# A change to a kernel

A Trainium2 kernel in Tile. Each change is traced through the code before it is run; then its result is given, and at the end why.

## The inputs

From the reference program:

~~~python
kernel_name = 'mk_conv_attn_hybrid_d4_conv_nhwc96_6cbbf9'
~~~

The reference program's inputs, by name, type and shape:

~~~text
x: float32 [4, 64, 64, 96]
L0_conv_W_in: float32 [384, 96]
L0_conv_conv_w: float32 [192, 192, 3, 3]
L0_conv_conv_b: float32 [192]
L0_conv_x_proj_w: float32 [38, 192]
L0_conv_dt_proj_w: float32 [192, 6]
L0_conv_dt_proj_b: float32 [192]
L0_conv_A_logs: float32 [192, 16]
L0_conv_Ds: float32 [192]
L0_conv_W_out: float32 [96, 192]
L1_conv_dw_kernel: float32 [3, 3, 1, 96]
L1_conv_dw_bias: float32 [96]
L1_conv_pw_kernel: float32 [1, 1, 96, 96]
L1_conv_pw_bias: float32 [96]
L1_conv_gamma: float32 [96]
L1_conv_beta: float32 [96]
L1_conv_moving_mean: float32 [96]
L1_conv_moving_var: float32 [96]
L2_attn_Wqkv: float32 [96, 288]
L2_attn_bqkv: float32 [288]
L2_attn_Wff: float32 [96, 96]
L2_attn_bff: float32 [96]
L2_ffn_W1: float32 [384, 96]
L2_ffn_b1: float32 [384]
L2_ffn_W2: float32 [96, 384]
L2_ffn_b2: float32 [96]
L3_attn_w1: float32 [192, 96]
L3_attn_bn1_gamma: float32 [192]
L3_attn_bn1_beta: float32 [192]
L3_attn_bn1_mean: float32 [192]
L3_attn_bn1_var: float32 [192]
L3_attn_r: float32 [192, 192]
L3_attn_i: float32 [192, 192]
L3_attn_rb: float32 [192]
L3_attn_ib: float32 [192]
L3_attn_w2: float32 [96, 192]
L3_attn_bn2_gamma: float32 [96]
L3_attn_bn2_beta: float32 [96]
L3_attn_bn2_mean: float32 [96]
L3_attn_bn2_var: float32 [96]
L3_ffn_W1: float32 [384, 96]
L3_ffn_b1: float32 [384]
L3_ffn_W2: float32 [96, 384]
L3_ffn_b2: float32 [96]
~~~

## The kernel

This version passes the check below.

~~~python
from contextlib import ExitStack
import numpy as np
import concourse.bass as bass
import concourse.tile as tile
from concourse import mybir
from concourse._compat import with_exitstack
F32 = mybir.dt.float32
F16 = mybir.dt.float16
F8 = mybir.dt.float8e5
AF = mybir.ActivationFunctionType
ALU = mybir.AluOpType
PSUM = bass.MemoryType.PSUM
DRAM = bass.MemoryType.DRAM
NB = 4
HW = 64
L = HW * HW
C = 96
DI = 192
NS = 16
NG = DI // 8
RK = 6
BLK = 512
NBLK = L // BLK
RPB = BLK // HW
HID = 384
N1 = 64
def conv_taps():
    return [(1, 1)] + [(y, x) for y in range(3) for x in range(3) if (y, x) != (1, 1)]
def tap_window(ky, kx, r0):
    dy, dx = ky - 1, kx - 1
    ra, rb = max(0, -dy - r0), min(RPB, HW - dy - r0)
    ca, cb = max(0, -dx), min(HW, HW - dx)
    return dy, dx, ra, rb, ca, cb
CH = 1024
NCH = L // CH
@with_exitstack
def layer0(ctx: ExitStack, tc: tile.TileContext, a: dict, x1):
    nc = tc.nc
    cp = ctx.enter_context(tc.tile_pool(name="a_const", bufs=1))
    big = ctx.enter_context(tc.tile_pool(name="a_big", bufs=1))
    wk = ctx.enter_context(tc.tile_pool(name="a_work", bufs=1))
    dr = ctx.enter_context(tc.tile_pool(name="a_dram", bufs=1, space=DRAM))
    ps = ctx.enter_context(tc.tile_pool(name="a_psum", bufs=1, space=PSUM))
    def const(name, shape, src):
        t = cp.tile(shape, F32, tag=name, name=name)
        nc.sync.dma_start(t, src)
        return t
    gavg = const("gavg", [C, C], a["gavg"])
    w_in = const("w_in", [C, 2 * DI], a["w_inT"])
    conv_w = const("conv_w", [C, 2, 9, DI], a["convT"])
    conv_b = const("conv_b", [C, 2], a["conv_b"])
    xproj = const("xproj", [C, 2, RK + 2 * NS], a["xprojT"])
    dt_w = const("dt_w", [RK, DI], a["dt_wT"])
    dt_b = const("dt_b", [C, 2], a["dt_b"])
    w_out = const("w_out", [C, 2, C], a["w_outT"])
    red = const("red", [128, 32], a["red"])
    d4 = const("d4", [C, 2], a["ds"])
    nega = const("nega", [128, NG], a["a_logs"])
    nc.vector.tensor_scalar(d4, d4, 4.0, None, ALU.mult)
    nc.scalar.activation(nega, nega, AF.Exp)
    one = cp.tile([C, 2], F32, tag="one", name="one")
    nc.vector.memset(one[:, 0:1], 1.0)
    nc.vector.memset(one[:, 1:2], -1.0)
    nc.vector.tensor_scalar(nega, nega, -1.0, None, ALU.mult)
    def dram(name, shape):
        return [dr.tile(shape, F32, tag=f"{name}{b}", name=f"{name}{b}") for b in range(NB)]
    delta_s = [dram("delta_s", [DI, L]), dram("deltaT_s", [DI, L])]
    du_s = [dram("du_s", [DI, L]), dram("duT_s", [DI, L])]
    bc_s = [dram("bc_s", [2 * NS, L]), dram("bcT_s", [2 * NS, L])]
    y_s = [dram("y_s", [DI, L]), dram("yT_s", [DI, L])]
    y2_s = dram("y2_s", [DI, L])
    ud_s = dram("ud_s", [DI, L])
    sz_s = dram("sz_s", [DI, L])
    def k2(name, shape=(C, BLK)):
        return wk.tile(list(shape), F32, tag="k2", name=name, bufs=11)
    def k10(name):
        return wk.tile([C, RPB + 2, HW], F32, tag="k10", name=name, bufs=2)
    def pre_psum(name, rows=C, cols=BLK):
        t = ps.tile([128, BLK], F32, tag="pre", name=name, bufs=3)
        return t[:rows, :cols]
    ordered = [False]
    def natural_exp():
        ins = nc.scalar.preload_act_table_set("natural_log_exp_and_others")
        if not ordered[0]:
            tc.keep_in_program_order(ins)
    def turn(src, dst):
        n = src.shape[0]
        yield "short"
        t = wk.tile([C, L], F32, tag="turn", name="turn")
        nc.sync.dma_start(t[:n, :], src)
        for q in range(NCH):
            yield "short"
            o = wk.tile([C, CH], F32, tag="turned", name="turned", bufs=2)
            w = CH // HW
            nc.scalar.copy(
                o[:n, :].rearrange("p (w h) -> p w h", h=HW),
                t[:n, :].rearrange("p (h w) -> p w h", w=HW)[:, q * w : (q + 1) * w, :],
            )
            nc.scalar.dma_start(dst[:, q * CH : (q + 1) * CH], o[:n, :])
    def pre(b):
        x = a["xT"][:, b * L : (b + 1) * L]
        stats = wk.tile([C, NBLK, 6], F32, tag="stats", name="stats")
        for i in range(0, NBLK, 2):
            yield "short"
            for k in (i, i + 1):
                xs = k2("xs")
                nc.sync.dma_start(xs, x[:, k * BLK : (k + 1) * BLK])
                nc.vector.bn_stats(stats[:, k, :], xs)
        yield "short"
        mv = wk.tile([C, 2], F32, tag="mv", name="mv")
        nc.vector.bn_aggr(mv, stats.rearrange("p a b -> p (a b)"))
        gn = wk.tile([C, 4], F32, tag="gn", name="gn", bufs=2)
        pm = pre_psum("pm", C, 1)
        nc.tensor.matmul(pm, lhsT=gavg, rhs=mv[:, 0:1], start=True, stop=True)
        yield "short"
        nc.vector.tensor_copy(gn[:, 2:3], pm)
        nc.vector.tensor_tensor(gn[:, 3:4], mv[:, 0:1], gn[:, 2:3], ALU.subtract)
        nc.vector.tensor_tensor(gn[:, 3:4], gn[:, 3:4], gn[:, 3:4], ALU.mult)
        nc.vector.tensor_tensor(gn[:, 3:4], gn[:, 3:4], mv[:, 1:2], ALU.add)
        pv = pre_psum("pv", C, 1)
        nc.tensor.matmul(pv, lhsT=gavg, rhs=gn[:, 3:4], start=True, stop=True)
        yield "short"
        nc.vector.tensor_scalar(gn[:, 3:4], pv, 1e-5, None, ALU.add)
        yield "long"
        nc.scalar.activation(gn[:, 3:4], gn[:, 3:4], AF.Sqrt)
        natural_exp()
        yield "short"
        nc.vector.reciprocal(gn[:, 0:1], gn[:, 3:4])
        nc.vector.tensor_tensor(gn[:, 1:2], gn[:, 2:3], gn[:, 0:1], ALU.mult)
        nc.vector.tensor_scalar(gn[:, 1:2], gn[:, 1:2], -1.0, None, ALU.mult)
        def rows_of(i):
            r0 = RPB * i
            return r0, max(r0 - 1, 0), min(r0 + RPB + 1, HW)
        def load_x(i):
            _, lo, hi = rows_of(i)
            xb = k10("xb")
            nc.sync.dma_start(
                xb[:, : hi - lo, :], x[:, lo * HW : hi * HW].rearrange("p (r w) -> p r w", w=HW)
            )
            return xb
        nxt = load_x(0)
        late = []
        for i in range(NBLK):
            r0, lo, hi = rows_of(i)
            n = hi - lo
            cols = slice(i * BLK, (i + 1) * BLK)
            def store(dst, src):
                late.append((dst, src))
            def flush():
                for dst, src in late:
                    nc.sync.dma_start(dst, src)
                late.clear()
            yield "short"
            flush()
            xb = nxt
            nc.scalar.activation(
                xb[:, :n, :], xb[:, :n, :], AF.Identity, scale=gn[:, 0:1], bias=gn[:, 1:2]
            )
            if i + 1 < NBLK:
                nxt = load_x(i + 1)
            xp = wk.tile([C, 2, RPB + 2, HW], F32, tag="xp", name="xp")
            parts = ((0, 5), (5, n))
            def project(c):
                ps_ = []
                for ra, rb in parts:
                    p = pre_psum("p_xp", C, (rb - ra) * HW)
                    nc.tensor.matmul(
                        p, lhsT=w_in[:, c * C : (c + 1) * C], rhs=xb[:, ra:rb, :],
                        start=True, stop=True,
                    )
                    ps_.append(p)
                return ps_
            def projected(c, ps_):
                for (ra, rb), p in zip(parts, ps_):
                    nc.scalar.copy(xp[:, c, ra:rb, :], p.rearrange("p (r w) -> p r w", w=HW))
            p0 = project(0)
            yield "short"
            projected(0, p0)
            p1 = project(1)
            yield "short"
            projected(1, p1)
            u = wk.tile([C, 2, BLK], F32, tag="u", name="u", bufs=2)
            def conv(oc):
                p = pre_psum("p_conv")
                pr = p.rearrange("p (r w) -> p r w", w=HW)
                todo = [(t, kc) for t in conv_taps() for kc in range(2)]
                for k, ((ky, kx), kc) in enumerate(todo):
                    dy, dx, ra, rb, ca, cb = tap_window(ky, kx, r0)
                    at = r0 + dy - lo
                    nc.tensor.matmul(
                        pr[:, ra:rb, ca:cb],
                        lhsT=conv_w[:, kc, ky * 3 + kx, oc * C : (oc + 1) * C],
                        rhs=xp[:, kc, at + ra : at + rb, ca + dx : cb + dx],
                        start=(k == 0), stop=(k == len(todo) - 1),
                    )
                return p
            def gate(c):
                p = pre_psum("p_z")
                nc.tensor.matmul(
                    p, lhsT=w_in[:, DI + c * C : DI + (c + 1) * C],
                    rhs=xb[:, r0 - lo : r0 - lo + RPB, :], start=True, stop=True,
                )
                return p
            pc = [conv(0)]
            yield "short"
            pc.append(conv(1))
            yield "short"
            pz = [gate(0)]
            yield "long"
            nc.scalar.activation(u[:, 0, :], pc[0], AF.Silu, bias=conv_b[:, 0:1])
            pz.append(gate(1))
            nc.scalar.activation(u[:, 1, :], pc[1], AF.Silu, bias=conv_b[:, 1:2])
            for c in range(2):
                sz = k2("sz")
                nc.scalar.activation(sz, pz[c], AF.Silu)
                nc.scalar.dma_start(sz_s[b][c * C : (c + 1) * C, cols], sz)
            natural_exp()
            yield "short"
            for c in range(2):
                ud = k2("ud")
                nc.scalar.mul(ud, u[:, c, :], d4[:, c : c + 1])
                nc.scalar.dma_start(ud_s[b][c * C : (c + 1) * C, cols], ud)
            px = pre_psum("p_xd", RK + 2 * NS)
            for c in range(2):
                nc.tensor.matmul(
                    px, lhsT=xproj[:, c, :], rhs=u[:, c, :], start=(c == 0), stop=(c == 1)
                )
            yield "short"
            xd = k2("xd", (RK + 2 * NS, BLK))
            nc.scalar.copy(xd, px)
            nc.scalar.dma_start(bc_s[0][b][:, cols], xd[RK : RK + 2 * NS, :])
            def step(c):
                p = pre_psum("p_dt")
                nc.tensor.matmul(
                    p, lhsT=dt_w[:, c * C : (c + 1) * C], rhs=xd[:RK, :], start=True, stop=True
                )
                return p
            def exponentials(c, p):
                e, r = k2("e"), k2("r")
                nc.scalar.activation(e, p, AF.Abs, bias=dt_b[:, c : c + 1])
                nc.scalar.activation(r, p, AF.Relu, bias=dt_b[:, c : c + 1])
                nc.scalar.activation(e, e, AF.Exp, scale=-1.0)
                return e, r
            def logarithms(e):
                w, lg = k2("w"), k2("lg")
                nc.scalar.activation(w, e, AF.Identity, bias=one[:, 0:1])
                nc.scalar.activation(lg, w, AF.Ln)
                nc.scalar.activation(w, w, AF.Identity, bias=one[:, 1:2])
                return w, lg
            def sums(c, e, r, w, lg):
                rows = slice(c * C, (c + 1) * C)
                nc.gpsimd.tensor_tensor(w, w, e, ALU.subtract)
                nc.gpsimd.tensor_tensor(r, r, lg, ALU.add)
                yield "short"
                nc.gpsimd.tensor_tensor(r, r, w, ALU.subtract)
                store(delta_s[0][b][rows, cols], r)
                du = k2("du")
                nc.gpsimd.tensor_tensor(du, r, u[:, c, :], ALU.mult)
                store(du_s[0][b][rows, cols], du)
            pd = step(0)
            yield "short"
            e0, r0_ = exponentials(0, pd)
            pd = step(1)
            yield "short"
            w0, lg0 = logarithms(e0)
            yield "short"
            e1, r1 = exponentials(1, pd)
            for k in sums(0, e0, r0_, w0, lg0):
                yield k
                flush()
                w1, lg1 = logarithms(e1)
            yield "short"
            flush()
            for k in sums(1, e1, r1, w1, lg1):
                yield k
        yield "short"
        flush()
    def turns(b):
        yield from turn(bc_s[0][b], bc_s[1][b])
        for c in range(2):
            rows = slice(c * C, (c + 1) * C)
            yield from turn(delta_s[0][b][rows, :], delta_s[1][b][rows, :])
            yield from turn(du_s[0][b][rows, :], du_s[1][b][rows, :])
    def turn_back(b):
        for c in range(2):
            rows = slice(c * C, (c + 1) * C)
            yield from turn(y_s[1][b][rows, :], y2_s[b][rows, :])
    def post(b):
        def load(i, c):
            rows, cols = slice(c * C, (c + 1) * C), slice(i * BLK, (i + 1) * BLK)
            ts = []
            for name, src in (("y_in", y_s[0]), ("u_in", ud_s), ("y2_in", y2_s), ("sz_in", sz_s)):
                t = k2(name)
                nc.sync.dma_start(t, src[b][rows, cols])
                ts.append(t)
            return ts
        yield "short"
        held = load(0, 0)
        for i in range(NBLK):
            cols = slice(i * BLK, (i + 1) * BLK)
            p = pre_psum("p_out")
            for c in range(2):
                yield "short"
                y, u, y2, sz = held
                if (i, c) != (NBLK - 1, 1):
                    held = load(i + c, 1 - c)
                nc.gpsimd.tensor_tensor(y, y, u, ALU.add)
                nc.gpsimd.tensor_tensor(y, y, y2, ALU.add)
                yield "short"
                nc.gpsimd.tensor_tensor(y, y, sz, ALU.mult)
                nc.tensor.matmul(p, lhsT=w_out[:, c, :], rhs=y, start=(c == 0), stop=(c == 1))
            xr = k2("xr")
            nc.sync.dma_start(xr, a["xT"][:, b * L + i * BLK : b * L + (i + 1) * BLK])
            yield "short"
            nc.vector.tensor_tensor(xr, p, xr, ALU.add)
            nc.scalar.activation(xr, xr, AF.Relu)
            nc.scalar.dma_start(x1[b][:, cols], xr)
    def chunk(q):
        return slice(q * CH, (q + 1) * CH)
    halves = [(b, o) for b in range(NB) for o in ((0, 1) if b < NB - 1 else (1, 0))]
    phases = [(b, g, o) for b, o in halves for g in range(NG)]
    N = len(phases)
    dls, Bs, Ss, reps, pys = {}, {}, {}, {}, {}
    def load_delta(n, q):
        if n < N:
            b, g, o = phases[n]
            t = dls[n, q] = big.tile([128, CH], F32, tag="dl", name="dl", bufs=6)
            nc.sync.dma_start(
                t, delta_s[o][b][g * 8 : g * 8 + 8, chunk(q)].unsqueeze(0).broadcast_to([NS, 8, CH])
            )
    def load_du(n, q):
        if n < N:
            b, g, o = phases[n]
            t = Bs[n, q] = big.tile([128, CH], F32, tag="B", name="B", bufs=8)
            nc.sync.dma_start(
                t, du_s[o][b][g * 8 : g * 8 + 8, chunk(q)].unsqueeze(0).broadcast_to([NS, 8, CH])
            )
    def load_rep(h, k, q):
        if h < len(halves):
            b, o = halves[h]
            t = reps[h, k, q] = big.tile([128, CH], F32, tag=f"rep{k}", name=f"rep{k}", bufs=NCH)
            nc.sync.dma_start(
                t,
                bc_s[o][b][k * NS : (k + 1) * NS, chunk(q)].unsqueeze(1).broadcast_to([NS, 8, CH]),
            )
    def times_b(n, q):
        if n < N:
            nc.gpsimd.tensor_tensor(Bs[n, q], Bs[n, q], reps[n // NG, 0, q], ALU.mult)
    def times_c(n, q):
        if n >= 0:
            nc.gpsimd.tensor_tensor(Ss[n, q], Ss[n, q], reps[n // NG, 1, q], ALU.mult)
    def decay(n, q):
        if n < N:
            pa = ps.tile([128, CH], F32, tag="pa", name="pa", bufs=2)
            g = phases[n][1]
            nc.scalar.activation(pa, dls[n, q], AF.Exp, scale=nega[:, g : g + 1])
            return pa
    def reduce(n, q):
        if n < 0:
            return
        if q % 2 == 1:
            pys[n, q // 2] = ps.tile([128, BLK], F32, tag="py", name="py")
        py = pys[n, q // 2]
        for k in range(2):
            at = 32 * (2 * (q % 2) + k)
            nc.tensor.matmul(
                py[at : at + 32, :], lhsT=red, rhs=Ss[n, q][:, k * BLK : (k + 1) * BLK],
                start=True, stop=True,
            )
    def result(n, half):
        if n < 0:
            return
        b, g, o = phases[n]
        ys = wk.tile([128, BLK], F32, tag="ys", name="ys", bufs=2)
        nc.scalar.copy(ys, pys.pop((n, half)))
        for j in range(4):
            i = 4 * half + j
            nc.scalar.dma_start(
                y_s[o][b][g * 8 : g * 8 + 8, i * BLK : (i + 1) * BLK], ys[32 * j : 32 * j + 8, :]
            )
    aside = []
    first = []
    def piece(long=True):
        while aside:
            if not first:
                first.append(next(aside[0], None))
            if first[0] == "long" and not long:
                return False
            if first.pop() is not None:
                first.append(next(aside[0], None))
                return True
            aside.pop(0)
        return False
    def surroundings(h):
        b, o = halves[h]
        if h % 2 == 0:
            if h == 0:
                yield from turns(0)
            if b > 0:
                yield from turn_back(b - 1)
                yield from post(b - 1)
            if b + 1 < NB:
                yield from pre(b + 1)
                yield from turns(b + 1)
        elif b + 1 == NB:
            yield from turn_back(b)
    for _ in pre(0):
        pass
    for q in range(NCH):
        load_rep(0, 0, q)
        load_du(0, q)
        load_delta(0, q)
        times_b(0, q)
    for q in range(NCH):
        load_rep(0, 1, q)
        load_du(1, q)
    with tc.manual_schedule():
        ordered[0] = True
        pa = decay(0, 0)
        last = {}
        for n in range(N + 1):
            h = n // NG
            end = n == N
            for q in range(NCH):
                if q == 0:
                    load_du(n + 1, 3) if n > 0 else None
                if q < 2:
                    load_delta(n + 1, q)
                if n % NG == 0 and n > 0 and q > 0:
                    load_rep(h, 1, q - 1)
                later = decay(n, q + 1) if q < 3 else decay(n, 2)
                if q == 0:
                    times_c(n - 1, 0)
                times_b(n + 1, q)
                if q == 0:
                    result(n - 1, 1)
                if q < 2:
                    reduce(n - 1, 1 - q)
                if q == 2:
                    result(n - 1, 0)
                if end:
                    continue
                s = Ss[n, q] = big.tile([128, CH], F32, tag="S", name="S", bufs=6)
                nc.vector.tensor_tensor_scan(
                    s, pa, Bs[n, q], Ss[n, q - 1][:, CH - 1 : CH] if q else 0.0, ALU.mult, ALU.add
                )
                if q < 3:
                    pa = later
                last[0] = later
            if end:
                break
            if n % NG == 0 and n > 0:
                load_rep(h, 1, 3)
            if n % NG == 1:
                aside.append(surroundings(h))
            for k, q in enumerate(reversed(range(NCH))):
                if k < 2:
                    load_delta(n + 1, 2 + k)
                if k > 0:
                    load_du(n + 2, k - 1)
                if n % NG == NG - 2:
                    load_rep(h + 1, 0, k)
                if k == 1:
                    pa, later = later, decay(n, 1)
                elif k == 2:
                    pa, later = later, decay(n, 0)
                elif k == 3:
                    pa, later = later, decay(n + 1, 0)
                R = Bs[n, q]
                nc.vector.tensor_tensor_scan(
                    R[:, ::-1], pa[:, ::-1], R[:, ::-1],
                    Bs[n, q + 1][:, 0:1] if k else 0.0, ALU.mult, ALU.add,
                )
                nc.vector.tensor_tensor(Ss[n, q], Ss[n, q], R, ALU.add)
                if k > 0:
                    times_c(n, q + 1)
                if k > 1:
                    reduce(n, q + 2)
                for _ in range(2 if k == 0 else 1):
                    piece(long=k == 0)
            pa = later
        while piece():
            pass
    ordered[0] = False
    for _ in post(NB - 1):
        pass
@with_exitstack
def layers123(ctx: ExitStack, tc: tile.TileContext, a: dict, x1, out):
    nc = tc.nc
    cp = ctx.enter_context(tc.tile_pool(name="b_const", bufs=1))
    big = ctx.enter_context(tc.tile_pool(name="b_big", bufs=2))
    setup = ExitStack()
    tmp = setup.enter_context(tc.tile_pool(name="b_setup", bufs=4))
    ps = ctx.enter_context(tc.tile_pool(name="b_psum", bufs=6, space=PSUM))
    def psum(name, rows=128, cols=BLK, tag="mm", bufs=6):
        return ps.tile([128, BLK], F32, tag=tag, name=name, bufs=bufs)[:rows, :cols]
    turn = [0]
    def evacuate(dst, src, relu=False):
        turn[0] ^= 1
        if turn[0]:
            nc.scalar.activation(dst, src, AF.Relu if relu else AF.Copy)
        elif relu:
            nc.vector.tensor_scalar(dst, src, 0.0, None, ALU.max)
        else:
            nc.vector.tensor_copy(dst, src)
    def const(name, shape, src):
        t = cp.tile(shape, F32, tag=name, name=name)
        nc.sync.dma_start(t, src)
        return t
    def scratch(name, shape):
        return tmp.tile(shape, F32, tag="w_tmp", name=name)
    ident = const("ident", [128, 128], a["ident"])
    mean_w = const("mean_w", [C, C], a["mean_w"])
    head_mask = const("head_mask", [C, C], a["head_mask"])
    dft1 = const("dft1", [128, 2, N1], a["dft1"])
    idft1 = const("idft1", [128, 2, N1], a["idft1"])
    def rsqrt(t, eps):
        nc.vector.tensor_scalar(t, t, eps, None, ALU.add)
        nc.scalar.activation(t, t, AF.Sqrt)
        nc.vector.reciprocal(t, t)
    pw = const("pw", [C, C], a["pw"])
    dw = const("dw", [C, 9], a["dw"])
    l1v = const("l1v", [C, 6], a["l1v"])
    taps = cp.tile([C, 9, C], F32, tag="taps", name="taps")
    for t in range(9):
        nc.vector.tensor_scalar(taps[:, t, :], pw, dw[:, t : t + 1], None, ALU.mult)
    l1s = cp.tile([C, 2], F32, tag="l1s", name="l1s")
    nc.vector.tensor_copy(l1s[:, 0:1], l1v[:, 5:6])
    rsqrt(l1s[:, 0:1], 1e-3)
    nc.vector.tensor_tensor(l1s[:, 0:1], l1s[:, 0:1], l1v[:, 2:3], ALU.mult)
    p = psum("p_dwb", C, 1)
    nc.tensor.matmul(p, lhsT=pw, rhs=l1v[:, 0:1], start=True, stop=True)
    nc.vector.tensor_tensor(l1s[:, 1:2], p, l1v[:, 1:2], ALU.add)
    nc.vector.tensor_tensor(l1s[:, 1:2], l1s[:, 1:2], l1v[:, 4:5], ALU.subtract)
    nc.vector.tensor_tensor(l1s[:, 1:2], l1s[:, 1:2], l1s[:, 0:1], ALU.mult)
    nc.vector.tensor_tensor(l1s[:, 1:2], l1s[:, 1:2], l1v[:, 3:4], ALU.add)
    wk_a = const("wk_a", [C + 1, C], a["wk_a"])
    wv_a = const("wv_a", [C + 1, C], a["wv_a"])
    wqT = const("wqT", [C, C], a["wqT"])
    bq = const("bq", [C, 1], a["bq"])
    wff = const("wff", [C, C], a["wff"])
    bff = const("bff", [C, 1], a["bff"])
    def quantised(name, shape, src):
        t = scratch(name + "_f", shape)
        nc.sync.dma_start(t, src)
        q = cp.tile(shape, F8, tag=name, name=name)
        nc.vector.tensor_copy(q, t, saturate=False)
        return q
    def ffn_weights(n):
        w1 = quantised(f"w1_{n}", [C, HID], a[f"{n}_W1T"])
        w2 = quantised(f"w2_{n}", [128, 3, C], a[f"{n}_W2T"])
        biases = []
        for k, shape in (("b1", [128, 3]), ("b2", [C, 1])):
            q = quantised(f"{k}q_{n}", shape, a[f"{n}_{k}"])
            t = cp.tile(shape, F32, tag=f"{k}_{n}", name=f"{k}_{n}")
            nc.vector.tensor_copy(t, q)
            biases.append(t)
        return w1, w2, *biases
    ffn2 = ffn_weights("L2")
    ffn3 = ffn_weights("L3")
    w1s = cp.tile([C + 1, DI], F32, tag="w1s", name="w1s")
    bn1 = {k: scratch(f"bn1_{k}", [C + 1, DI]) for k in ("gamma", "beta", "mean", "var")}
    for k, t in bn1.items():
        nc.sync.dma_start(t, a[f"bn1_{k}"].broadcast_to([C + 1, DI]))
    nc.sync.dma_start(w1s[0:C, :], a["w1T"])
    rsqrt(bn1["var"], 1e-5)
    nc.vector.tensor_tensor(bn1["gamma"], bn1["gamma"], bn1["var"], ALU.mult)
    nc.vector.tensor_tensor(w1s[0:C, :], w1s[0:C, :], bn1["gamma"][0:C, :], ALU.mult)
    nc.vector.tensor_tensor(bn1["mean"], bn1["mean"], bn1["gamma"], ALU.mult)
    nc.vector.tensor_tensor(bn1["beta"], bn1["beta"], bn1["mean"], ALU.subtract)
    nc.vector.tensor_copy(w1s[C : C + 1, :], bn1["beta"][C : C + 1, :])
    filt = cp.tile([128, DI], F32, tag="filt", name="filt")
    nc.sync.dma_start(filt[0:N1, :], a["rd"].broadcast_to([N1, DI]))
    nc.sync.dma_start(filt[N1:128, :], a["idg"].broadcast_to([N1, DI]))
    imp = cp.tile([128, DI], F32, tag="imp", name="imp")
    nc.vector.memset(imp, 0.0)
    nc.sync.dma_start(imp[0:1, :], a["rb"])
    nc.sync.dma_start(imp[N1 : N1 + 1, :], a["ib"])
    nc.vector.tensor_scalar(imp, imp, float(N1), None, ALU.mult)
    w2a = const("w2a", [128, C], a["w2T"][0:128, :])
    w2b = const("w2b", [N1, C], a["w2T"][128:DI, :])
    bn2 = const("bn2", [C, 4], a["bn2"])
    s2 = cp.tile([C, 2], F32, tag="s2", name="s2")
    nc.vector.tensor_copy(s2[:, 0:1], bn2[:, 3:4])
    rsqrt(s2[:, 0:1], 1e-5)
    nc.vector.tensor_tensor(s2[:, 0:1], s2[:, 0:1], bn2[:, 0:1], ALU.mult)
    nc.vector.tensor_tensor(s2[:, 1:2], bn2[:, 2:3], s2[:, 0:1], ALU.mult)
    nc.vector.tensor_tensor(s2[:, 1:2], bn2[:, 1:2], s2[:, 1:2], ALU.subtract)
    setup.close()
    wk = ctx.enter_context(tc.tile_pool(name="b_work", bufs=2))
    def blk(i):
        return slice(i * BLK, (i + 1) * BLK)
    def b16(name):
        return big.tile([128, L], F32, tag="b16", name=name, bufs=2)
    def layer1(b, t):
        x = b16("x1")
        for h in range(2):
            nc.sync.dma_start(x[:C, h * L // 2 : (h + 1) * L // 2], x1[b][:, h * L // 2 : (h + 1) * L // 2])
        x3 = x[:C, :].rearrange("p (r w) -> p r w", w=HW)
        for i in range(NBLK):
            r0 = i * RPB
            p = psum("p_l1", C)
            p3 = p.rearrange("p (r w) -> p r w", w=HW)
            for k, (ky, kx) in enumerate(conv_taps()):
                dy, dx, ra, rb, ca, cb = tap_window(ky, kx, r0)
                nc.tensor.matmul(
                    p3[:, ra:rb, ca:cb], lhsT=taps[:, ky * 3 + kx, :],
                    rhs=x3[:, r0 + dy + ra : r0 + dy + rb, ca + dx : cb + dx],
                    start=(k == 0), stop=(k == 8),
                )
            nc.scalar.activation(t[:, blk(i)], p, AF.Identity, scale=l1s[:, 0:1], bias=l1s[:, 1:2])
    def layernorm(t, dst):
        xc = dst if dst.dtype == F32 else b16("xc")[:C, :]
        for h in range(2):
            half = range(h * NBLK // 2, (h + 1) * NBLK // 2)
            pv = psum("p_var", 128, 16, tag="acc", bufs=2)
            for i in half:
                pm = psum("p_mean", C)
                nc.tensor.matmul(pm, lhsT=mean_w, rhs=t[:, blk(i)], start=True, stop=True)
                nc.vector.tensor_tensor(xc[:, blk(i)], t[:, blk(i)], pm, ALU.subtract)
                sq = wk.tile([C, BLK], F32, tag="sq", name="sq")
                nc.scalar.activation(sq, xc[:, blk(i)], AF.Square)
                for j in range(4):
                    k = (i - half[0]) * 4 + j
                    nc.tensor.matmul(
                        pv[:, k : k + 1], lhsT=sq[:, j * 128 : (j + 1) * 128],
                        rhs=mean_w[:, 0:1], start=True, stop=True,
                    )
            rs = wk.tile([128, 16], F32, tag="rs", name="rs")
            nc.vector.tensor_scalar(rs, pv, 1e-5, None, ALU.add)
            nc.scalar.activation(rs, rs, AF.Sqrt)
            nc.vector.reciprocal(rs, rs)
            for i in half:
                pr = psum("p_rstd", C)
                for j in range(4):
                    k = (i - half[0]) * 4 + j
                    nc.tensor.matmul(
                        pr[:, j * 128 : (j + 1) * 128],
                        lhsT=rs[:, k : k + 1].broadcast_to([128, C]), rhs=ident,
                        start=True, stop=True,
                    )
                if dst.dtype == F32:
                    nc.vector.tensor_tensor(dst[:, blk(i)], xc[:, blk(i)], pr, ALU.mult)
                else:
                    nc.vector.tensor_tensor(
                        dst[:, blk(i)], xc[:, blk(i)], pr, ALU.mult, saturate=False
                    )
    def attention(t):
        ln = b16("ln_a")[:C, :]
        layernorm(t, ln)
        pg = psum("p_gram", C + 1, C + 1, tag="acc", bufs=2)
        for i in range(NBLK):
            pt = psum("p_tok", 128, 4 * C).rearrange("p (j c) -> p j c", c=C)
            for j in range(4):
                at = i * BLK + j * 128
                nc.tensor.transpose(pt[:, j, :], ln[:, at : at + 128], ident[:C, :C])
            lt = wk.tile([128, 4, C + 1], F32, tag="lt", name="lt")
            nc.gpsimd.memset(lt[:, :, C : C + 1], 1.0)
            evacuate(lt[:, :, 0:C], pt)
            for j in range(4):
                nc.tensor.matmul(
                    pg, lhsT=lt[:, j, :], rhs=lt[:, j, :],
                    start=(i == 0 and j == 0), stop=(i == NBLK - 1 and j == 3),
                )
        def small(name, rows, cols=C):
            return wk.tile([rows, cols], F32, tag="at", name=name, bufs=4)
        def product(name, rows, lhsT, rhs):
            p = psum("p_" + name, rows, C)
            nc.tensor.matmul(p, lhsT=lhsT, rhs=rhs, start=True, stop=True)
            return p
        gram = small("gram", C + 1, C + 1)
        nc.vector.tensor_copy(gram, pg)
        gk = small("gk", C + 1)
        nc.vector.tensor_copy(gk, product("gk", C + 1, gram, wk_a))
        vk = small("vk", C)
        nc.vector.tensor_tensor(vk, product("vk", C, wv_a, gk), head_mask, ALU.mult)
        kvw = small("kvw", C)
        nc.vector.tensor_copy(kvw, product("kvw", C, vk, wff))
        m = small("m", C)
        nc.vector.tensor_copy(m, product("m", C, wqT, kvw))
        bias = wk.tile([C, 1], F32, tag="at_bias", name="at_bias")
        pb = psum("p_bias", C, 1)
        nc.tensor.matmul(pb, lhsT=kvw, rhs=bq, start=True, stop=True)
        nc.vector.tensor_tensor(bias, pb, bff, ALU.add)
        for i in range(NBLK):
            p = psum("p_att", C)
            nc.tensor.matmul(p, lhsT=m, rhs=ln[:, blk(i)], start=True, stop=True)
            nc.vector.scalar_tensor_tensor(
                t[:, blk(i)], p, bias, t[:, blk(i)], ALU.add, ALU.add
            )
    def feed_forward(t, weights, done=None):
        w1, w2, b1, b2 = weights
        q = wk.tile([C, L], F8, tag="q8", name="q8", bufs=1)
        layernorm(t, q)
        for i in range(NBLK):
            y = wk.tile([128, 3, BLK], F16, tag="y16", name="y16")
            for j in range(3):
                p = psum("p_f1")
                nc.tensor.matmul(
                    p, lhsT=w1[:, j * 128 : (j + 1) * 128], rhs=q[:, blk(i)],
                    start=True, stop=True,
                )
                nc.scalar.copy(y[:, j, :], p)
                nc.vector.tensor_scalar(y[:, j, :], y[:, j, :], b1[:, j : j + 1], None, ALU.add)
            h = wk.tile([128, 3, BLK], F8, tag="h8", name="h8")
            nc.vector.tensor_scalar(h, y, 0.0, None, ALU.max, saturate=False)
            p = psum("p_f2", C)
            for j in range(3):
                nc.tensor.matmul(
                    p, lhsT=w2[:, j, :], rhs=h[:, j, :], start=(j == 0), stop=(j == 2)
                )
            z = wk.tile([C, BLK], F16, tag="z16", name="z16")
            nc.scalar.copy(z, p)
            nc.vector.tensor_scalar(z, z, b2, None, ALU.add)
            nc.vector.tensor_tensor(t[:, blk(i)], t[:, blk(i)], z, ALU.add)
            if done is not None:
                done(i)
    def spectral(t):
        ln = b16("ln_s")
        nc.gpsimd.memset(ln[C : C + 1, :], 1.0)
        layernorm(t, ln[:C, :])
        ln3 = ln[: C + 1, :].rearrange("p (n1 n2) -> p n1 n2", n2=N1)
        zs = []
        for hc in range(3):
            hs = slice(hc * N1, (hc + 1) * N1)
            hb = big.tile([128, N1, N1], F32, tag="hb", name="hb", bufs=2)
            for n0 in range(0, N1, 8):
                p = psum("p_h").rearrange("p (n h) -> p n h", h=N1)
                for j in range(8):
                    for half in (0, N1):
                        nc.tensor.matmul(
                            p[half : half + N1, j, :], lhsT=ln3[:, :, n0 + j], rhs=w1s[:, hs],
                            start=True, stop=True,
                        )
                nc.vector.scalar_tensor_tensor(
                    hb[:, n0 : n0 + 8, :], p, 0.0,
                    filt[:, hs].unsqueeze(1).broadcast_to([128, 8, N1]), ALU.max, ALU.mult,
                )
            nc.vector.tensor_tensor(hb[:, 0, :], hb[:, 0, :], imp[:, hs], ALU.add)
            z = big.tile([128, N1, N1], F32, tag="z", name="z", bufs=3)
            for h0 in range(0, N1, 8):
                p = psum("p_dft1").rearrange("p (h k) -> p h k", k=N1)
                for j in range(8):
                    for ri in range(2):
                        nc.tensor.matmul(
                            p[ri * N1 : (ri + 1) * N1, j, :], lhsT=hb[:, :, h0 + j],
                            rhs=dft1[:, ri, :], start=True, stop=True,
                        )
                evacuate(z[:, :, h0 : h0 + 8], p.rearrange("p h k -> p k h"))
            zs.append(z)
        os_ = [
            big.tile([128, N1, C // 2], F32, tag="hb", name=f"o{k}", bufs=2) for k in range(2)
        ]
        for k0 in range(0, N1, 4):
            if k0 % 8 == 0:
                tw = wk.tile([128, 8, 128], F32, tag="tw", name="tw")
                nc.sync.dma_start(tw, a["dft2"][:, k0 : k0 + 8, :])
            pa = psum("p_dft2a").rearrange("p (k m) -> p k m", m=128)
            pb = psum("p_dft2b", N1).rearrange("p (k m) -> p k m", m=128)
            for j in range(4):
                for hc, dst in enumerate((pa[0:N1], pa[N1:128], pb)):
                    nc.tensor.matmul(
                        dst[:, j, :], lhsT=zs[hc][:, k0 + j, :], rhs=tw[:, k0 % 8 + j, :],
                        start=True, stop=True,
                    )
            ya = wk.tile([128, 4, 128], F32, tag="ya", name="ya")
            yb = wk.tile([N1, 4, 128], F32, tag="yb", name="yb")
            evacuate(ya, pa, relu=True)
            evacuate(yb, pb, relu=True)
            po = psum("p_o", 128, 4 * C).rearrange("p (k c) -> p k c", c=C)
            for j in range(4):
                nc.tensor.matmul(po[:, j, :], lhsT=ya[:, j, :], rhs=w2a, start=True, stop=False)
                nc.tensor.matmul(po[:, j, :], lhsT=yb[:, j, :], rhs=w2b, start=False, stop=True)
            for k in range(2):
                evacuate(os_[k][:, k0 : k0 + 4, :], po[:, :, k * C // 2 : (k + 1) * C // 2])
        vs = [big.tile([128, N1 // 2, C], F32, tag="z", name=f"v{k}", bufs=3) for k in range(2)]
        for c0 in range(0, C, 8):
            p = psum("p_idft1").rearrange("p (c n) -> p c n", n=N1)
            for j in range(8):
                c = c0 + j
                for ri in range(2):
                    nc.tensor.matmul(
                        p[ri * N1 : (ri + 1) * N1, j, :],
                        lhsT=os_[c // (C // 2)][:, :, c % (C // 2)],
                        rhs=idft1[:, ri, :], start=True, stop=True,
                    )
            for k in range(2):
                evacuate(
                    vs[k][:, :, c0 : c0 + 8],
                    p[:, :, k * N1 // 2 : (k + 1) * N1 // 2].rearrange("p c n -> p n c"),
                )
        t3 = t.rearrange("p (n1 n2) -> p n2 n1", n2=N1)
        for n0 in range(0, N1, 8):
            tw = wk.tile([128, 8, N1], F32, tag="itw", name="itw")
            nc.sync.dma_start(tw, a["idft2"][:, n0 : n0 + 8, :])
            p = psum("p_idft2", C).rearrange("p (n m) -> p n m", m=N1)
            for j in range(8):
                n = n0 + j
                nc.tensor.matmul(
                    p[:, j, :], lhsT=vs[n // (N1 // 2)][:, n % (N1 // 2), :], rhs=tw[:, j, :],
                    start=True, stop=True,
                )
            o = wk.tile([C, 8, N1], F32, tag="o_bn", name="o_bn")
            nc.scalar.activation(o, p, AF.Identity, scale=s2[:, 0:1], bias=s2[:, 1:2])
            nc.vector.tensor_tensor(
                t3[:, n0 : n0 + 8, :], t3[:, n0 : n0 + 8, :], o, ALU.add
            )
    for b in range(NB):
        t = big.tile([C, L], F32, tag="t", name="t", bufs=2)
        layer1(b, t)
        attention(t)
        feed_forward(t, ffn2)
        spectral(t)
        def store(i):
            nc.sync.dma_start(out[:, b * L + i * BLK : b * L + (i + 1) * BLK], t[:, blk(i)])
        feed_forward(t, ffn3, store)
def kernel_body(tc: tile.TileContext, a: dict, out):
    with tc.tile_pool(name="x1", bufs=1, space=DRAM) as dr:
        x1 = [dr.tile([C, L], F32, tag=f"x1_{b}", name=f"x1_{b}") for b in range(NB)]
        layer0(tc, a, x1)
        layers123(tc, a, x1, out)
def host_layout(i):
    f = lambda v: np.ascontiguousarray(v)
    cols = lambda v, n: f(v.reshape(n, -1).T)
    o = {}
    o["xT"] = f(i["x"].reshape(NB * L, C).T)
    o["w_inT"] = f(i["L0_conv_W_in"].T)
    w = i["L0_conv_conv_w"].reshape(DI, 2, C, 9)
    o["convT"] = f(w.transpose(2, 1, 3, 0))
    o["conv_b"] = cols(i["L0_conv_conv_b"], 2)
    o["xprojT"] = f(i["L0_conv_x_proj_w"].reshape(RK + 2 * NS, 2, C).transpose(2, 1, 0))
    o["dt_wT"] = f(i["L0_conv_dt_proj_w"].T)
    o["dt_b"] = cols(i["L0_conv_dt_proj_b"], 2)
    o["a_logs"] = f(i["L0_conv_A_logs"].reshape(NG, 8, NS).transpose(2, 1, 0).reshape(128, NG))
    o["ds"] = cols(i["L0_conv_Ds"], 2)
    o["w_outT"] = f(i["L0_conv_W_out"].reshape(C, 2, C).transpose(2, 1, 0))
    ch = np.arange(C) // 3
    o["gavg"] = (ch[:, None] == ch[None, :]).astype(np.float32) / np.float32(3)
    o["red"] = (np.arange(128)[:, None] % 8 == np.arange(32)[None, :]).astype(np.float32)
    o["ident"] = np.eye(128, dtype=np.float32)
    o["mean_w"] = np.full((C, C), 1.0 / C, np.float32)
    head = np.arange(C) // 16
    o["head_mask"] = (head[:, None] == head[None, :]).astype(np.float32) * np.float32(16**-0.5)
    o["pw"] = f(i["L1_conv_pw_kernel"].reshape(C, C))
    o["dw"] = f(i["L1_conv_dw_kernel"].reshape(9, C).T)
    o["l1v"] = f(
        np.stack(
            [i["L1_conv_" + k] for k in ("dw_bias", "pw_bias", "gamma", "beta", "moving_mean", "moving_var")],
            axis=1,
        )
    )
    w, v = i["L2_attn_Wqkv"], i["L2_attn_bqkv"]
    o["wk_a"] = f(np.concatenate([w[:, C : 2 * C], v[None, C : 2 * C]]))
    o["wv_a"] = f(np.concatenate([w[:, 2 * C :], v[None, 2 * C :]]))
    o["wqT"] = f(w[:, :C].T)
    o["bq"] = f(v[:C].reshape(C, 1))
    o["wff"] = f(i["L2_attn_Wff"])
    o["bff"] = f(i["L2_attn_bff"].reshape(C, 1))
    for n in ("L2", "L3"):
        o[f"{n}_W1T"] = f(i[f"{n}_ffn_W1"].T)
        o[f"{n}_W2T"] = f(i[f"{n}_ffn_W2"].reshape(C, 3, 128).transpose(2, 1, 0))
        o[f"{n}_b1"] = cols(i[f"{n}_ffn_b1"], 3)
        o[f"{n}_b2"] = f(i[f"{n}_ffn_b2"].reshape(C, 1))
    for k in ("gamma", "beta", "mean", "var"):
        o[f"bn1_{k}"] = f(i[f"L3_attn_bn1_{k}"].reshape(1, DI))
    o["w1T"] = f(i["L3_attn_w1"].T)
    o["rd"] = f(np.diagonal(i["L3_attn_r"]).reshape(1, DI))
    o["idg"] = f(np.diagonal(i["L3_attn_i"]).reshape(1, DI))
    o["rb"] = f(i["L3_attn_rb"].reshape(1, DI))
    o["ib"] = f(i["L3_attn_ib"].reshape(1, DI))
    o["w2T"] = f(i["L3_attn_w2"].T)
    o["bn2"] = f(np.stack([i["L3_attn_bn2_" + k] for k in ("gamma", "beta", "mean", "var")], axis=1))
    n = np.arange(N1)
    turn = lambda k: np.exp(2j * np.pi * (k % L) / L)
    def pairs(m, axis):
        return f(
            np.concatenate(
                [np.concatenate([m.real, m.imag], axis), np.concatenate([-m.imag, m.real], axis)]
            ).astype(np.float32)
        )
    e = turn(L // N1 * n[:, None] * n[None, :])
    o["dft1"] = pairs(e.conj()[:, None, :], 1)
    o["idft1"] = pairs(e[:, None, :], 1)
    m = turn(n[:, None, None] * (n[None, :, None] + N1 * n[None, None, :])) / N1
    o["dft2"] = pairs(m.conj(), 2)
    m = turn(n[:, None, None] * (N1 * n[None, None, :] + n[None, :, None])) / N1
    o["idft2"] = f(np.concatenate([m.real, -m.imag]).astype(np.float32))
    return o
def kernel(**inputs):
    import concourse.bacc as bacc
    from concourse.bass_utils import run_bass_kernel_spmd
    nc = bacc.Bacc("TRN2", target_bir_lowering=False, num_devices=1)
    arrays, args = {}, {}
    for name, v in host_layout({k: np.asarray(v) for k, v in inputs.items()}).items():
        arrays[f"in_{name}"] = v
        args[name] = nc.dram_tensor(
            f"in_{name}", v.shape, mybir.dt.from_np(v.dtype), kind="ExternalInput"
        ).ap()
    out = nc.dram_tensor("out_0", (C, NB * L), F32, kind="ExternalOutput").ap()
    with tile.TileContext(nc) as tc:
        kernel_body(tc, args, out)
    r = run_bass_kernel_spmd(nc, [arrays], core_ids=[0])
    return np.ascontiguousarray(np.asarray(r.results[0]["out_0"]).T).reshape(NB, HW, HW, C)
~~~

## The check

Each version is built for the chip and then run in the instruction-level simulator with its race detector on. The run must end, and the outputs must be finite and agree with the reference within bounds. A version can fail by a data race, a semaphore race, a deadlock, NaN or inf, wrong values, a read of memory that it has not written, or a refusal by the build. The simulator fills memory that was never written with NaN and refuses most reads of bytes that still belong to an earlier tile. Tile gives a tile its slot at its first write; tiles of one tag take their slots in the order in which the code first writes them, while other ready work may be reordered; a deadlock over slots is found when the kernel is built.

## Change 1, to the kernel above

~~~diff
--- before.py
+++ after.py
@@ -85,7 +85,7 @@
             tc.keep_in_program_order(ins)
     def turn(src, dst):
         n = src.shape[0]
-        yield "short"
+        yield "load"
         t = wk.tile([C, L], F32, tag="turn", name="turn")
         nc.sync.dma_start(t[:n, :], src)
         for q in range(NCH):
@@ -100,12 +100,14 @@
     def pre(b):
         x = a["xT"][:, b * L : (b + 1) * L]
         stats = wk.tile([C, NBLK, 6], F32, tag="stats", name="stats")
-        for i in range(0, NBLK, 2):
-            yield "short"
-            for k in (i, i + 1):
-                xs = k2("xs")
-                nc.sync.dma_start(xs, x[:, k * BLK : (k + 1) * BLK])
-                nc.vector.bn_stats(stats[:, k, :], xs)
+        held = []
+        for i in range(NBLK + 2):
+            yield "sum"
+            if i >= 2:
+                nc.vector.bn_stats(stats[:, i - 2, :], held[i - 2])
+            if i < NBLK:
+                held.append(k2("xs"))
+                nc.sync.dma_start(held[i], x[:, i * BLK : (i + 1) * BLK])
         yield "short"
         mv = wk.tile([C, 2], F32, tag="mv", name="mv")
         nc.vector.bn_aggr(mv, stats.rearrange("p a b -> p (a b)"))
@@ -182,9 +184,12 @@
             u = wk.tile([C, 2, BLK], F32, tag="u", name="u", bufs=2)
             def conv(oc):
                 p = pre_psum("p_conv")
+                pc.append(p)
                 pr = p.rearrange("p (r w) -> p r w", w=HW)
                 todo = [(t, kc) for t in conv_taps() for kc in range(2)]
                 for k, ((ky, kx), kc) in enumerate(todo):
+                    if k % 3 == 0:
+                        yield "matmul"
                     dy, dx, ra, rb, ca, cb = tap_window(ky, kx, r0)
                     at = r0 + dy - lo
                     nc.tensor.matmul(
@@ -193,7 +198,6 @@
                         rhs=xp[:, kc, at + ra : at + rb, ca + dx : cb + dx],
                         start=(k == 0), stop=(k == len(todo) - 1),
                     )
-                return p
             def gate(c):
                 p = pre_psum("p_z")
                 nc.tensor.matmul(
@@ -201,10 +205,10 @@
                     rhs=xb[:, r0 - lo : r0 - lo + RPB, :], start=True, stop=True,
                 )
                 return p
-            pc = [conv(0)]
-            yield "short"
-            pc.append(conv(1))
-            yield "short"
+            pc = []
+            yield from conv(0)
+            yield from conv(1)
+            yield "matmul"
             pz = [gate(0)]
             yield "long"
             nc.scalar.activation(u[:, 0, :], pc[0], AF.Silu, bias=conv_b[:, 0:1])
@@ -251,7 +255,7 @@
                 rows = slice(c * C, (c + 1) * C)
                 nc.gpsimd.tensor_tensor(w, w, e, ALU.subtract)
                 nc.gpsimd.tensor_tensor(r, r, lg, ALU.add)
-                yield "short"
+                yield "sum"
                 nc.gpsimd.tensor_tensor(r, r, w, ALU.subtract)
                 store(delta_s[0][b][rows, cols], r)
                 du = k2("du")
@@ -265,15 +269,14 @@
             w0, lg0 = logarithms(e0)
             yield "short"
             e1, r1 = exponentials(1, pd)
-            for k in sums(0, e0, r0_, w0, lg0):
-                yield k
-                flush()
-                w1, lg1 = logarithms(e1)
+            yield from sums(0, e0, r0_, w0, lg0)
             yield "short"
             flush()
-            for k in sums(1, e1, r1, w1, lg1):
-                yield k
-        yield "short"
+            w1, lg1 = logarithms(e1)
+            yield "sum"
+            flush()
+            yield from sums(1, e1, r1, w1, lg1)
+        yield "sum"
         flush()
     def turns(b):
         yield from turn(bc_s[0][b], bc_s[1][b])
@@ -294,19 +297,19 @@
                 nc.sync.dma_start(t, src[b][rows, cols])
                 ts.append(t)
             return ts
-        yield "short"
+        yield "load"
         held = load(0, 0)
         for i in range(NBLK):
             cols = slice(i * BLK, (i + 1) * BLK)
             p = pre_psum("p_out")
             for c in range(2):
-                yield "short"
+                yield "sum"
                 y, u, y2, sz = held
                 if (i, c) != (NBLK - 1, 1):
                     held = load(i + c, 1 - c)
                 nc.gpsimd.tensor_tensor(y, y, u, ALU.add)
                 nc.gpsimd.tensor_tensor(y, y, y2, ALU.add)
-                yield "short"
+                yield "sum"
                 nc.gpsimd.tensor_tensor(y, y, sz, ALU.mult)
                 nc.tensor.matmul(p, lhsT=w_out[:, c, :], rhs=y, start=(c == 0), stop=(c == 1))
             xr = k2("xr")
@@ -320,7 +323,7 @@
     halves = [(b, o) for b in range(NB) for o in ((0, 1) if b < NB - 1 else (1, 0))]
     phases = [(b, g, o) for b, o in halves for g in range(NG)]
     N = len(phases)
-    dls, Bs, Ss, reps, pys = {}, {}, {}, {}, {}
+    dls, Bs, Ss, reps, pys, yss = {}, {}, {}, {}, {}, {}
     def load_delta(n, q):
         if n < N:
             b, g, o = phases[n]
@@ -368,29 +371,33 @@
                 start=True, stop=True,
             )
     def result(n, half):
+        if n >= 0:
+            ys = yss[n, half] = wk.tile([128, BLK], F32, tag="ys", name="ys", bufs=2)
+            nc.scalar.copy(ys, pys.pop((n, half)))
+    def store_result(n, half):
         if n < 0:
             return
         b, g, o = phases[n]
-        ys = wk.tile([128, BLK], F32, tag="ys", name="ys", bufs=2)
-        nc.scalar.copy(ys, pys.pop((n, half)))
+        ys = yss.pop((n, half))
         for j in range(4):
             i = 4 * half + j
-            nc.scalar.dma_start(
+            nc.sync.dma_start(
                 y_s[o][b][g * 8 : g * 8 + 8, i * BLK : (i + 1) * BLK], ys[32 * j : 32 * j + 8, :]
             )
     aside = []
     first = []
-    def piece(long=True):
+    def pieces(**most):
         while aside:
             if not first:
                 first.append(next(aside[0], None))
-            if first[0] == "long" and not long:
-                return False
-            if first.pop() is not None:
+            if first[0] is None:
+                first.pop()
+                aside.pop(0)
+            elif most.get(first[0], 0) == 0:
+                return
+            else:
+                most[first.pop()] -= 1
                 first.append(next(aside[0], None))
-                return True
-            aside.pop(0)
-        return False
     def surroundings(h):
         b, o = halves[h]
         if h % 2 == 0:
@@ -417,7 +424,6 @@
     with tc.manual_schedule():
         ordered[0] = True
         pa = decay(0, 0)
-        last = {}
         for n in range(N + 1):
             h = n // NG
             end = n == N
@@ -434,6 +440,10 @@
                 times_b(n + 1, q)
                 if q == 0:
                     result(n - 1, 1)
+                if q == 1:
+                    store_result(n - 1, 1)
+                if q == 3:
+                    store_result(n - 1, 0)
                 if q < 2:
                     reduce(n - 1, 1 - q)
                 if q == 2:
@@ -446,7 +456,7 @@
                 )
                 if q < 3:
                     pa = later
-                last[0] = later
+                pieces(matmul=1, load=1)
             if end:
                 break
             if n % NG == 0 and n > 0:
@@ -466,21 +476,25 @@
                     pa, later = later, decay(n, 0)
                 elif k == 3:
                     pa, later = later, decay(n + 1, 0)
-                R = Bs[n, q]
                 nc.vector.tensor_tensor_scan(
-                    R[:, ::-1], pa[:, ::-1], R[:, ::-1],
-                    Bs[n, q + 1][:, 0:1] if k else 0.0, ALU.mult, ALU.add,
-                )
-                nc.vector.tensor_tensor(Ss[n, q], Ss[n, q], R, ALU.add)
+                    pa[:, ::-1], pa[:, ::-1], Bs[n, q][:, ::-1],
+                    edge if k else 0.0, ALU.mult, ALU.add,
+                )
+                if k < 3:
+                    edge = wk.tile([128, 1], F32, tag="edge", name="edge", bufs=2)
+                    nc.vector.tensor_copy(edge, pa[:, 0:1])
+                nc.vector.tensor_tensor(Ss[n, q], Ss[n, q], pa, ALU.add)
                 if k > 0:
                     times_c(n, q + 1)
                 if k > 1:
                     reduce(n, q + 2)
-                for _ in range(2 if k == 0 else 1):
-                    piece(long=k == 0)
+                if k == 0:
+                    pieces(matmul=1, sum=1, load=1, short=2, long=1)
+                else:
+                    pieces(matmul=1, sum=1, load=1, short=1)
             pa = later
-        while piece():
-            pass
+        while aside:
+            pieces(matmul=9, sum=9, load=9, short=9, long=9)
     ordered[0] = False
     for _ in post(NB - 1):
         pass
~~~

### Trace

1. The diff, in order.
   - `turn`: first label becomes "load"; tag turn (1 buffer).
   - `pre`: statistics become ten "sum" steps; tag k2 (11 buffers), at most three `xs` named.
   - `conv`: becomes a generator appending to `pc`, with "matmul" labels every third matmul; tag pre (3 banks).
   - `sums` and its callers: `du` of c=0 is now made before `w1, lg1`; flushes move.
   - `post`: labels only.
   - `result`: split into a copy and `store_result` through `yss`; stores move from scalar to sync; tag ys (2 buffers).
   - `piece` becomes `pieces` with a budget per label; forward calls are added and `last` goes.
   - Reverse scan: writes `pa` (PSUM, 2 buffers of 2 banks) in place of `Bs`; a new tag edge [128,1] (2 buffers) carries the boundary.

2. Reverse scan operands. The scan reads `pa[:, ::-1]` from PSUM, `Bs[n, q][:, ::-1]` from SBUF and `edge` as a scalar. The Trainium skill's PSUM page allows one PSUM tensor input and fp32 VectorE writes; both hold. The later add has `Ss` in SBUF and `pa` in PSUM, also one. Output and in0 are the same elements in the same order, so each decay is read before its place is overwritten.

3. Does any later reader want the decays that are overwritten? Forward q=2 leaves pa = decay(n,3); at q=3 `later` is decay(n,2), and pa stays decay(n,3) because `if q < 3` fails. Forward scans write S, so pa is intact. Then k=0 uses decay(n,3), k=1 decay(n,2), k=2 decay(n,1), k=3 decay(n,0), each a fresh tile, and each overwrite is that tile's last multiplication. At the end pa = decay(n+1,0). For n=191 that is None, and trip 192 takes `continue` before any scan. The values hold.

4. Can the pa slots jam? decay(n,1) at k=1 needs the slot of decay(n,3). Its last readers, namely the scan, the edge copy and the add, all stand in k=0. decay(n,0) at k=2 needs decay(n,2), finished in k=1. decay(n+1,0) at k=3 follows k=2, and the next trip's decay(n+1,1) follows k=3. Every release stands earlier in the program.

5. Edge. At k=0 the initial value is 0.0 and edge is copied from `pa[:, 0:1]`, the last element of the reversed scan. k=1 reads it, then takes a second slot; k=2 reads that, then takes the slot of the k=0 edge, already read by k=1; k=3 reads only. That boundary equals the old `Bs[n, q + 1][:, 0:1]`. Written before read on each trip.

6. B slots. `load_du(n+2, 0)` at k=1 takes the ninth tile's place; B(n,3) was last read by the scan of k=0. k=2 takes B(n,2), read at k=1; k=3 takes B(n,1); `load_du(n + 1, 3)` at the next q=0 takes B(n-1,0), read at its k=3. The change only shortens these lives. Growth of SBUF is tiny: edge is at most a few dozen bytes twice, beside roughly 198 KiB, under the 208 KiB usable.

7. Result stores. `yss[n,1]` is set at q=0 and popped at q=1; `yss[n,0]` is set at q=2 and popped at q=3. On trip 192 both happen before `if end: continue`. The two ys slots: the copy at q=0 takes the place stored at q=1 of the preceding trip. Could sync, waiting for the scalar copy, block loads that this copy needs? The copy depends on reduces of trip n-1, whose du and delta loads were all issued before on sync. No cycle.

8. Do the side pieces keep up with the main loop? A load emitted ahead of its DRAM write would read nothing valid. Per trip there are 5 shorts, 4 sums, 1 long and 8 matmuls. Half 0: turns(0), with 20 shorts, runs n=1..4, needed at n=22. The first pre sum fits at n=4; ten sums end at n=7, and Sqrt runs at n=8 k=0. Block 0 reaches its long at n=10. Each block then takes three trips: long, five shorts and a sum in n; short, two sums and three shorts with the first matmul in n+1; eight matmuls in n+2; four more in n+3. Longs fall at 10, 13, ..., 31; turns(1) ends about n=36. Its data is first wanted at n=46.

9. The heavier half, h=2, starts at n=49: turn_back takes 8 shorts to n=50 k=1; post blocks end at n=51..58 k=0; sums end at n=60; longs are at 63..84; the last flush is at n=85 k=2; 20 turn shorts end in n=89. The first need is `load_rep(4, 0, k)` and `load_du(96, ...)` at n=94. Five trips spare. h=4 shifts by 48: done in 137, needed at 142. Half 7's turn_back starts at n=169, after the stores of n=167 are emitted at n=168.

10. Does `pieces` end? All five labels have budgets in the final drain; None pops the generator. A zero budget returns with the label kept in `first`, so no segment is lost.

11. The k2 order in a block: sz, sz, ud, ud, xd, e0, r0, w0, lg0, e1, r1, du0, w1, lg1, du1. du0, the twelfth, reuses the first sz, already stored. r1's store is flushed in the next block's first short. du0 is stored by the flush before w1's consumers finish; du1 at the next first short or the final flush. Post holds 8, or 5 with xr. The xs tiles hold three. All within 11.

12. The pre banks: conv(0), conv(1) and gate(0) fill three; gate(1) comes after Silu of pc[0]. `pc = []` precedes both `yield from conv`, and pc[0], pc[1] are complete before "long". Each accumulation has its own bank, while interleaved reduce matmuls write the py bank, so the PSUM page's clearing by the first matmul touches no open group. The k=0 tap (1,1) covers the full block. The xs read by `bn_stats(stats[:, i - 2, :], ...)` was loaded two steps before; i=8, 9 finish columns 6 and 7.

13. The riskiest new access is the in-place reverse scan into `pa`, closed by `pa, later = later, decay(n, 1)` giving every reverse chunk its own fresh tile; next is the five-trip margin before n=94. No fault was found, so a pass is forecast.

Verdict before the run: it passes the check (chance of passing: 88 in 100).

### Result

The version passed the check. It also gave the right result on a Trainium2 chip.

## Why change 1 passed

A near version produced NaN or inf:

~~~text
NonfiniteError: bcT_s3_126 has 131072 nan elements, 100%
~~~

From that version to this one:

~~~diff
--- before.py
+++ after.py
@@ -86,5 +86,5 @@
     def turn(src, dst):
         n = src.shape[0]
-        yield "short"
+        yield "load"
         t = wk.tile([C, L], F32, tag="turn", name="turn")
         nc.sync.dma_start(t[:n, :], src)
@@ -103,5 +103,5 @@
         held = []
         for i in range(NBLK + 2):
-            yield "short"
+            yield "sum"
             if i >= 2:
                 nc.vector.bn_stats(stats[:, i - 2, :], held[i - 2])
@@ -256,5 +256,5 @@
                 nc.gpsimd.tensor_tensor(w, w, e, ALU.subtract)
                 nc.gpsimd.tensor_tensor(r, r, lg, ALU.add)
-                yield "short"
+                yield "sum"
                 nc.gpsimd.tensor_tensor(r, r, w, ALU.subtract)
                 store(delta_s[0][b][rows, cols], r)
@@ -270,13 +270,12 @@
             yield "short"
             e1, r1 = exponentials(1, pd)
-            for k in sums(0, e0, r0_, w0, lg0):
-                yield k
-                flush()
-                w1, lg1 = logarithms(e1)
+            yield from sums(0, e0, r0_, w0, lg0)
             yield "short"
             flush()
-            for k in sums(1, e1, r1, w1, lg1):
-                yield k
-        yield "short"
+            w1, lg1 = logarithms(e1)
+            yield "sum"
+            flush()
+            yield from sums(1, e1, r1, w1, lg1)
+        yield "sum"
         flush()
     def turns(b):
@@ -299,5 +298,5 @@
                 ts.append(t)
             return ts
-        yield "short"
+        yield "load"
         held = load(0, 0)
         for i in range(NBLK):
@@ -305,5 +304,5 @@
             p = pre_psum("p_out")
             for c in range(2):
-                yield "short"
+                yield "sum"
                 y, u, y2, sz = held
                 if (i, c) != (NBLK - 1, 1):
@@ -311,5 +310,5 @@
                 nc.gpsimd.tensor_tensor(y, y, u, ALU.add)
                 nc.gpsimd.tensor_tensor(y, y, y2, ALU.add)
-                yield "short"
+                yield "sum"
                 nc.gpsimd.tensor_tensor(y, y, sz, ALU.mult)
                 nc.tensor.matmul(p, lhsT=w_out[:, c, :], rhs=y, start=(c == 0), stop=(c == 1))
@@ -388,15 +387,16 @@
     aside = []
     first = []
-    def piece(kinds=("matmul", "short", "long")):
+    def pieces(**most):
         while aside:
             if not first:
                 first.append(next(aside[0], None))
-            if first[0] is not None and first[0] not in kinds:
-                return False
-            if first.pop() is not None:
+            if first[0] is None:
+                first.pop()
+                aside.pop(0)
+            elif most.get(first[0], 0) == 0:
+                return
+            else:
+                most[first.pop()] -= 1
                 first.append(next(aside[0], None))
-                return True
-            aside.pop(0)
-        return False
     def surroundings(h):
         b, o = halves[h]
@@ -457,5 +457,5 @@
                 if q < 3:
                     pa = later
-                piece(("matmul",))
+                pieces(matmul=1, load=1)
             if end:
                 break
@@ -489,9 +489,11 @@
                 if k > 1:
                     reduce(n, q + 2)
-                for _ in range(2 if k == 0 else 1):
-                    piece(("matmul", "short", "long")[: 3 if k == 0 else 2])
+                if k == 0:
+                    pieces(matmul=1, sum=1, load=1, short=2, long=1)
+                else:
+                    pieces(matmul=1, sum=1, load=1, short=1)
             pa = later
-        while piece():
-            pass
+        while aside:
+            pieces(matmul=9, sum=9, load=9, short=9, long=9)
     ordered[0] = False
     for _ in post(NB - 1):
~~~

The weak point is the pace of the work set aside. `halves` gives batch 3 the order (1, 0), so half 6 reads turned data first: at n=142 `load_rep(h + 1, 0, k)` loads `bc_s[1][3]`. Only the job appended at n=97 writes it, after `turn_back(1)`, `post(1)` and `pre(3)`.

In this version `pieces(matmul=1, sum=1, load=1, short=1)` budgets each kind separately, with `short=2, long=1` at k=0. A trip admits 5 shorts, 4 sums, 8 loads, 8 matmuls and 1 long; a block of `pre` takes three trips and `turns(3)` ends at n=137, five trips early.

The near version's `piece` advanced one step a call, and loads and sums bore the label "short". Its five reverse calls a trip therefore paid for all of these together, and for longs and some matmuls. Its message, `bcT_s3_126 has 131072 nan elements, 100%`, has every element it counts as NaN, so likely nothing of what was read had been written when the load was emitted. The message does not name the read. The rule comes from the code and the check: code order alone puts the write before the load, and unwritten memory is NaN.

The trace in hindsight. The forecast was right. Steps 8 and 9 decide it: the simulated pace recounts correctly, and "done in 137, needed at 142" is the true tight margin.

Step 8 is false in "Its data is first wanted at n=46": half 2 is (1, 0), so turned batch 1 is first wanted at n=70.

Step 9 is false in "Five trips spare" for h=2: half 4 is (2, 0) and reads what `pre` finished at n=85, nine trips early; turned batch 2 is wanted at n=118. Step 13 repeats it with "five-trip margin before n=94", and ranks the scan into `pa` above the pace.

The pass settles the in-place scan, the edge tile and the sync stores.

To carry over. When steps of a background generator are relabelled or re-budgeted, count the trip in which each DRAM tile's last write is emitted against the trip of its first load, half by half, with the actual order of halves.
